# A change to a kernel

A Trainium2 kernel in raw Bass. Each change is traced through the code before it is run; then its result is given, and at the end why.

## The inputs

From the reference program:

~~~python
kernel_name = 'mk_xattn_ffn_d2_seqx_r8_9555c8'
~~~

The reference program's inputs, by name, type and shape:

~~~text
x: float32 [16, 128, 128]
ctx_1024: float32 [16, 77, 128]
L0_ffn_Wq: float32 [4, 128, 128]
L0_ffn_bq: float32 [4, 128]
L0_ffn_Wk: float32 [4, 128, 128]
L0_ffn_bk: float32 [4, 128]
L0_ffn_Wv: float32 [4, 128, 128]
L0_ffn_bv: float32 [4, 128]
L0_ffn_Wg1: float32 [128, 128]
L0_ffn_bg1: float32 [128]
L0_ffn_Wg2: float32 [128, 4]
L0_ffn_bg2: float32 [4]
L0_ffn_Wo: float32 [128, 128]
L0_ffn_bo: float32 [128]
L1_xattn_Wq: float32 [128, 128]
L1_xattn_Wk: float32 [128, 128]
L1_xattn_Wv: float32 [128, 128]
L1_xattn_Wo: float32 [128, 128]
L1_ffn_Wq: float32 [16, 128, 8]
L1_ffn_Wk: float32 [16, 128, 8]
L1_ffn_Wv: float32 [16, 128, 8]
L1_ffn_gate_W: float32 [128, 8]
L1_ffn_W1: float32 [8, 128, 512]
L1_ffn_b1: float32 [8, 512]
L1_ffn_W2: float32 [8, 512, 128]
L1_ffn_b2: float32 [8, 128]
L1_ffn_ln1_g: float32 [128]
L1_ffn_ln1_b: float32 [128]
L1_ffn_ln2_g: float32 [128]
L1_ffn_ln2_b: float32 [128]
~~~

## The kernel

This version passes the check below. Parts that the changes do not touch are left out, as marked.

~~~python
from contextlib import ExitStack
import numpy as np
import concourse.bass as bass
from concourse import mybir
F32 = mybir.dt.float32
F16 = mybir.dt.float16
ALU = mybir.AluOpType
ACT = mybir.ActivationFunctionType
X_AXIS = mybir.AxisListType.X
B, T, D, NKC = 16, 128, 128, 77
NH, HD = 16, 8
E0, E1, FF = 4, 8, 512
GROUP = 4
NS = 2
LANES = 2 * NS
SPS = GROUP // NS
W = SPS * T
NG = B // GROUP
CH = FF // 128
UNITS = E1 * CH
NQ = 4
NT = NH // NQ
VW = HD + 1
EPS = 1e-5
KEYS = {"B": T, "C": NKC, "D": T}
SCALE = {"B": HD ** -0.5, "C": HD ** -0.5, "D": D ** -0.5}
MASKED = -60000.0
PACK = (("ident", 128), ("w0", E0 * 3 * D), ("wg1", D), ("wo0", D), ("wq", D), ("wqp", D), ("wk", D), ("wkp", D),
        ("wv", D), ("wo1", D), ("dq", D), ("dk", D), ("dv", D), ("wg2", E0), ("gate", E1), ("bg1", 1),
        ("b0", 3 * E0), ("b1", UNITS), ("cos", T), ("sin", T), ("triL0", SPS * E0 * E0), ("triU0", SPS * E0 * E0),
        ("triL1", SPS * E1 * E1), ("triU1", SPS * E1 * E1))
PACK_AT, PACK_W = {}, 0
for _n, _w in PACK:
    PACK_AT[_n] = (PACK_W, PACK_W + _w)
    PACK_W += _w
ROWS = (("g1", D), ("b1", D), ("g2", D), ("b2", D), ("bg2", E0))
ROWS_AT, ROWS_W = {}, 0
for _n, _w in ROWS:
    ROWS_AT[_n] = (ROWS_W, ROWS_W + _w)
    ROWS_W += _w
HALF = (("ident16", 128), ("maskS", NT * T), ("maskST", NT * T), ("ones", NT * W), ("zeros", NT * W))
HALF_AT, HALF_W = {}, 0
for _n, _w in HALF:
    HALF_AT[_n] = (HALF_W, HALF_W + _w)
    HALF_W += _w
HOPS = (("ctxT", "A.xT", "A.s", "A.pT", "A.o", "B.xT", "B.hid", "B.lg", "B.qk", "B.v", "B.mt", "C.k", "C.v",
         "B.pv", "B.oT", "B.wo"),
        ("C.xT", "C.q", "C.mt", "C.pv", "C.oT", "C.wo",
         "D.xT", "D.qk", "D.v", "D.mt", "D.pv", "D.yT", "D.lg", "D.cT"))
NORMS = (("A", "B"), ("C", "D", "D2"))
LAYERS = (("B",), ("C", "D"))
UPP = SPS * NQ
LOW_DVE = (1, 3, 5)
BANKS, RING = 2, 4
STACK_DMAS = 3 * NT + 1
MAX_DMAS = NT
def way(half):
    def hop(t, name):
        return t, ("hop", name)
    def units(kind, t, L):
        return [(t + n * PITCH, (kind, L, n)) for n in range(UPP)]
    def exps(t, L):
        return (units("E", t, L) + units("PV", t + LAG, L)
                + [(t + PITCH * (n + 1) + 0.6, ("low", L, n)) for n in range(UPP)])
    def norm(t, n):
        return [(t, ("ln1", n)), (t + 2, ("ln2", n))]
    if half == 0:
        return ([(-4, ("load",)), hop(0, "ctxT")] + norm(0, "A")
                + [hop(3, "A.xT"), hop(4.5, "A.s"), hop(7, "A.pT"), hop(8.5, "A.o")] + norm(10, "B")
                + [hop(13, "B.xT"), hop(14.5, "B.hid"), hop(16, "B.lg"), hop(23, "B.qk"), (25, ("stack", "B")),
                   hop(26, "B.v")] + units("M", 37, "B") + [hop(46, "B.mt"), hop(48, "C.k"), hop(50, "C.v")]
                + exps(53, "B") + [hop(66, "B.pv"), hop(67.5, "B.oT"), hop(69, "B.wo")])
    return (norm(0, "C") + [hop(3, "C.xT"), hop(4.5, "C.q"), (8, ("stack", "C"))] + units("M", 19, "C")
            + [hop(28, "C.mt")] + exps(34, "C") + [hop(47, "C.pv"), hop(48.5, "C.oT"), hop(50, "C.wo")]
            + norm(51.5, "D") + [hop(54.5, "D.xT"), hop(56, "D.qk"), (58, ("stack", "D")), hop(59, "D.v")]
            + units("M", 70, "D") + [hop(79, "D.mt")] + exps(85, "D") + [hop(98, "D.pv")] + norm(99.5, "D2")
            + [(102.5, ("y",)), hop(104, "D.yT"), hop(105.5, "D.lg"), hop(109, "D.cT")])
def schedule():
    due = []
    for lane in range(LANES):
        for t, st in way(lane // NS):
            t += START[lane]
            due.append((t % PERIOD, lane // NS + int(t // PERIOD), (st[0], lane) + st[1:]))
    t = MOE_START
    due.append((t, 2, ("moe_start",)))
    for n in range(UNITS):
        due.append((t + (MOE_END - t) * (n + 0.5) / UNITS, 2, ("moe", n)))
    due.append((MOE_END, 2, ("moe_end",)))
    due.sort(key=lambda d: d[0])
    return [d[1:] for d in due]
PERIOD = 115.0
START = (7.0, 19.0, 0.0, 12.0)
PITCH = 1.0
LAG = 3.5
MOE_START, MOE_END = 8.5, 102.0
STEPS = schedule()
def numbers():
    counts = {"bank": 0, "E": 0, "low dve": 0, "low pool": 0}
    table = [{} for _ in range(NG)]
    for it in range(NG + 2):
        before = dict(counts)
        for age, st in STEPS:
            if 0 <= it - age < NG and st[0] in ("M", "E", "low"):
                kinds = {"M": ("bank",), "E": ("bank", "E"),
                         "low": ("low dve" if st[-1] in LOW_DVE else "low pool",)}[st[0]]
                for kind in kinds:
                    table[it - age][(kind,) + st] = counts[kind]
                    counts[kind] += 1
        if it == 2:
            per = {kind: counts[kind] - before[kind] for kind in counts}
    return table, per
NUMBERS, PER_ITERATION = numbers()
N_CONST = 7
LINKS = 102
def build(nc, x, ctx, pack, rows, half, w1, w2, b2, bo, out):
    with ExitStack() as stack:
        def sb(name, shape, dt=F32):
            return stack.enter_context(nc.sbuf_tensor(name, shape, dt))
        def sem(name):
            return stack.enter_context(nc.semaphore(name))
        def per_lane(make, name, *a):
            return [make(f"{name}{s}", *a) for s in range(LANES)]
        def first(make, name, *a):
            return [make(f"{name}{s}", *a) for s in range(NS)] + [None] * NS
        def second(make, name, *a):
            return [None] * NS + [make(f"{name}{s}", *a) for s in range(NS, LANES)]
# ... lines 127 to 136 left out
        neghalf = sb("neghalf", [128, GROUP])
        def P(name, rows_=128):
            a, b = PACK_AT[name]
            return pk[0:rows_, a:b]
        def R(name):
            a, b = ROWS_AT[name]
            return rw[:, a:b]
        def H(name):
            a, b = HALF_AT[name]
            return hf[:, a:b]
# ... lines 147 to 163 left out
        hid = first(sb, "hid", [128, SPS])
        hidw = first(sb, "hidw", [128, SPS, 128])
        lg = per_lane(sb, "lg", [128, SPS * E1])
# ... lines 167 to 182 left out
        hl = per_lane(sb, "hl", [128, 4, W], F16)
        hlC = first(sb, "hlC", [128, 4, W], F16)
        qk = per_lane(sb, "qk", [128, 2, NT, W], F16)
# ... lines 186 to 193 left out
        on = per_lane(sb, "on", [128, SPS, D])
        oT = per_lane(sb, "oT", [128, W])
# ... lines 196 to 202 left out
        yT = second(sb, "yT", [128, W])
        combT = second(sb, "combT", [E1, W])
        ring = RING * NT * T
        def in_ring(view):
            return view.rearrange("p (r w) -> p r w", r=RING)
# ... lines 208 to 223 left out
        bk = [stack.enter_context(nc.psum_tensor(f"bk{i}", [128, NT * T], F32)) for i in range(BANKS)]
        mb = [stack.enter_context(nc.psum_tensor(f"mb{i}", [128, 512], F32)) for i in range(LANES)]
        ub = stack.enter_context(nc.psum_tensor("ub", [128, GROUP * T], F32))
        db = stack.enter_context(nc.psum_tensor("db", [128, GROUP * D], F32))
        s_const = sem("s_const")
        s_w1hi, s_w1lo = sem("s_w1hi"), sem("s_w1lo")
        s_init_dve, s_init_pool = sem("s_init_dve"), sem("s_init_pool")
        s_ones = sem("s_ones")
        s_loaded = first(sem, "s_loaded")
        s_hop = per_lane(sem, "s_hop")
        s_read = per_lane(sem, "s_read")
        s_ve = per_lane(sem, "s_ve")
        s_rstd = per_lane(sem, "s_rstd")
        s_xn = per_lane(sem, "s_xn")
        s_nmA = first(sem, "s_nmA")
        s_hidw = first(sem, "s_hidw")
        s_lsub = per_lane(sem, "s_lsub")
        s_lexp = per_lane(sem, "s_lexp")
        s_wc = first(sem, "s_wc")
        s_qkf = first(sem, "s_qkf")
        s_hi = per_lane(sem, "s_hi")
        s_hl = per_lane(sem, "s_hl")
        s_stack = per_lane(sem, "s_stack")
        s_vhi = per_lane(sem, "s_vhi")
        s_m8 = per_lane(sem, "s_m8")
        s_max = per_lane(sem, "s_max")
        s_on = per_lane(sem, "s_on")
        s_xnb = second(sem, "s_xnb")
        s_y = second(sem, "s_y")
        s_base = second(sem, "s_base")
        s_comb = second(sem, "s_comb")
        s_full = [sem(f"s_full{i}") for i in range(BANKS)]
        s_free = [sem(f"s_free{i}") for i in range(BANKS)]
# ... lines 257 to 265 left out
        c_pool, c_poolF = sem("c_pool"), sem("c_poolF")
        def after(eng, s, value):
            if not (isinstance(value, int) and value <= 0):
                eng.wait_ge(s, value)
        def turn(lists, g, name):
            items = next(l for l in lists if name in l)
            return g * len(items) + items.index(name) + 1
        def hop(g, name):
            return turn(HOPS, g, name)
        def read(g, name):
            return hop(g, name) + 1
        def layer(g, L):
            return turn(LAYERS, g, L)
        def norm(g, N):
            return turn(NORMS, g, N)
        def values(s, L):
            return (vhiC[s % NS], vloC[s % NS]) if L == "C" else (vhi[s], vlo[s])
        def value_heads(t):
            return t[:, :, :, 0:HD].rearrange("p i h e -> p (i h) e")
        def bank_heads(bank, L):
            return bank[0:KEYS[L], 0:W].rearrange("p (n e) -> p n e", e=HD)
        def exp_unit(count, s, L, u):
            unit = ("E", s, L, u)
            return count("E", unit, RING)[0], count("E", unit)[1]
        def low_part(eng, count, st, done):
            _, s, L, u = st
            p, n = exp_unit(count, s, L, u)
            eng.wait_ge(s_exp, n + 1)
            nk = KEYS[L]
            eng.tensor_tensor(plo[0:nk, p, :], probs[0:nk, p, :], phi[0:nk, p, :], ALU.subtract
                              ).then_inc(done, 1)
        def run(eng, step, begin=None):
            def once(it):
                if begin:
                    begin(it)
                for age, st in STEPS:
                    if isinstance(it, int) and not 0 <= it - age < NG:
                        continue
                    def count(kind, unit, ring=1):
                        if isinstance(it, int):
                            n = NUMBERS[it - age][(kind,) + unit]
                            return n % ring, n // ring
                        n, per = NUMBERS[2 - age][(kind,) + unit], PER_ITERATION[kind]
                        assert NUMBERS[3 - age][(kind,) + unit] == n + per and per % ring == 0
                        return n % ring, it * (per // ring) + (n // ring - 2 * (per // ring))
                    step(it - age if age else it, count, st)
            for it in (0, 1):
                once(it)
            with eng.Fori(2, NG) as it:
                once(it)
            for it in (NG, NG + 1):
                once(it)
        block = stack.enter_context(nc.Block())
        @block.sync
        def _(sp):
            for dst, src in ((pk, pack), (hf, half), (w1f, w1), (w2f, w2), (b2f, b2), (bof, bo)):
                sp.dma_start(dst[:], src).then_inc(s_const, 16)
            sp.dma_start(rw[:], rows.partition_broadcast(128)).then_inc(s_const, 16)
            sp.wait_ge(s_const, N_CONST * 16)
            for s in range(LANES):
                sp.dma_start(qk[s][3:128:4, 1, :, :], H("ones")[0:32].rearrange("p (t w) -> p t w", t=NT)
                             ).then_inc(s_ones, 16)
            def step(g, count, st):
                kind = st[0]
                if kind == "load":
                    s = st[1]
                    after(sp, s_read[s], read(g - 1, "A.o"))
                    sp.sem_inc(s_passed[1], 1)
                    b0 = g * GROUP + s * SPS
                    sp.dma_start(xin[s][:], x[bass.ds(b0, SPS)].rearrange("b t d -> t b d")
                                 ).then_inc(s_loaded[s], 16)
                    sp.dma_start(cin[s][:], ctx[bass.ds(b0, SPS)].rearrange("b t d -> t b d")
                                 ).then_inc(s_loaded[s], 16)
                elif kind == "stack":
                    _, s, L = st
                    sp.wait_ge(s_hl[s], layer(g, L))
                    src = hlC[s - NS] if L == "C" else hl[s]
                    for t in range(NT):
                        rows_ = slice(32 * t, 32 * t + 32)
                        for r, pick in enumerate((src[rows_, 0:4:2, :], src[rows_, 0:4:3, :], src[rows_, 1:3, :])):
                            sp.dma_start(qk[s][r:128:4, :, t, :], pick).then_inc(s_stack[s], 16)
                    sp.dma_start(qk[s][3:128:4, 0, :, :], H("zeros")[0:32].rearrange("p (t w) -> p t w", t=NT)
                                 ).then_inc(s_stack[s], 16)
                elif kind == "hop" and st[2].endswith("mt"):
                    _, s, h = st
                    sp.wait_ge(s_read[s], read(g, h))
                    for t in range(NT):
                        sp.dma_start(qk[s][3:128:4, 0, t, :], mT[s][32 * t:32 * t + 32, :]
                                     ).then_inc(s_max[s], 16)
                elif kind == "moe_end":
                    sp.wait_ge(s_outb, g + 2)
                    sp.sem_inc(s_passed[1], 1)
                    sp.dma_start(out[bass.ds(g * GROUP, GROUP)].rearrange("b t d -> t b d"), outb[:]
                                 ).then_inc(s_store, 16)
            run(sp, step)
            sp.wait_ge(s_store, 1 + 16 * NG)
        @block.tensor
        def _(pe):
            mm = pe.matmul
            ident, ident16 = P("ident"), H("ident16")
            def hop_step(g, s, h):
                bank = mb[s]
                pe.wait_ge(s_read[s], hop(g, h))
                if h == "ctxT":
                    pe.wait_ge(s_loaded[s], 32 * (g + 1))
                    for i in range(SPS):
                        last = pe.transpose(bank[:, i * NKC:(i + 1) * NKC], cin[s][:, i, :], P("ident", NKC)[:, 0:NKC])
                elif h in ("A.xT", "B.xT", "C.xT", "D.xT"):
                    N = h[0]
                    pe.wait_ge(s_xn[s], norm(g, N))
                    src = xnD[s] if N == "D" else xn[s]
                    for i in range(SPS):
# ... lines 378 to 420 left out
                elif h.endswith("mt"):
                    pe.wait_ge(s_m8[s], layer(g, h[0]) * SPS)
                    half_bank = bank[:].bitcast(F16)
                    for i in range(SPS):
                        last = pe.transpose(half_bank[:, i * T:(i + 1) * T],
                                            m8[s][:, i, :, :].rearrange("p h e -> p (h e)"), ident16)
                elif h.endswith("oT"):
                    pe.wait_ge(s_on[s], layer(g, h[0]))
                    for i in range(SPS):
                        last = pe.transpose(bank[:, i * T:(i + 1) * T], on[s][:, i, :], ident)
# ... lines 431 to 445 left out
                    pe.wait_ge(s_comb[s], g + 1)
                    for i in range(SPS):
                        last = pe.transpose(bank[0:E1, i * T:(i + 1) * T], comb[:, (s - NS) * SPS + i, :], ident)
                last.then_inc(s_hop[s], 1)
            def stack_rows(s, n, q, t, i, width):
                return qk[s][32 * q:32 * q + 32, n, t, i * T:i * T + width]
            def weighted(g, count, s, L, u):
                i, q = divmod(u, NQ)
                if u == 0:
                    pe.wait_ge(s_read[s], hop(g, L + ".pv"))
                    if L == "C":
                        pe.wait_ge(s_read[s - NS], read(g, "C.v"))
                p, n = exp_unit(count, s, L, u)
                pe.wait_ge(s_exp, n + 1)
                if u in LOW_DVE:
                    pe.wait_ge(s_lodve, count("low dve", ("low", s, L, u))[1] + 1)
                else:
                    pe.wait_ge(s_lopool, count("low pool", ("low", s, L, u))[1] + 1)
                nk = KEYS[L]
                v_hi, v_lo = values(s, L)
                for t in range(NT):
                    h = NQ * t + q
                    o = mb[s][:, (i * NH + h) * VW:(i * NH + h + 1) * VW]
                    high, low = (e[0:nk, p, t * T:(t + 1) * T] for e in (phi, plo))
                    mm(o, high, v_hi[0:nk, i, h, :], start=True, stop=False)
                    mm(o, high, v_lo[0:nk, i, h, :], start=False, stop=False)
                    last = mm(o, low, v_hi[0:nk, i, h, :], start=False, stop=True)
                last.then_inc(s_pv, 1)
            def scores(g, count, st, q_first):
                _, s, L, u = st
                i, q = divmod(u, NQ)
                nk = KEYS[L]
                b, j = count("bank", st, BANKS)
                pe.wait_ge(s_free[b], j + 1)
                for t in range(NT):
                    qs, ks = stack_rows(s, 0, q, t, i, T), stack_rows(s, 1, q, t, i, nk)
                    o = bk[b][:, t * nk:(t + 1) * nk] if q_first else bk[b][0:nk, t * T:(t + 1) * T]
                    last = mm(o, qs if q_first else ks, ks if q_first else qs, start=L != "D" or t == 0,
                              stop=L != "D")
                if L == "D":
                    last = mm(bk[b][:], ident16, H("maskS" if q_first else "maskST"), start=False, stop=True)
                last.then_inc(s_full[b], 1)
            def down(g, k):
                e, c = divmod(k, CH)
                if c == 0:
                    pe.wait_ge(s_acc, g * (E1 + 1) + e + 2)
                pe.wait_ge(s_relu, g * UNITS + k + 2)
                for i in range(GROUP):
                    last = mm(db[:, i * D:(i + 1) * D], hT[:, k % 2, i * T:(i + 1) * T], w2f[:, k, :],
                              start=c == 0 and i == 0, stop=c == CH - 1, skip_group_check=True)
                last.then_inc(s_down, 1)
            def step(g, count, st):
                kind = st[0]
                if kind == "hop" and not st[2].endswith("pv"):
                    hop_step(g, st[1], st[2])
                elif kind == "M":
                    _, s, L, u = st
                    if u == 0:
                        pe.wait_ge(s_stack[s], layer(g, L) * 16 * STACK_DMAS)
                    scores(g, count, st, True)
                elif kind == "E":
                    _, s, L, u = st
                    if u == 0:
                        pe.wait_ge(s_max[s], layer(g, L) * 16 * MAX_DMAS)
                    scores(g, count, st, False)
                elif kind == "PV":
                    weighted(g, count, *st[1:])
                elif kind == "moe_start":
                    pe.wait_ge(s_acc, g * (E1 + 1) + 1)
                    for i in range(GROUP):
                        s = NS + i // SPS
                        if i % SPS == 0:
                            pe.wait_ge(s_read[s], read(g, "D.cT"))
                        last = mm(db[:, i * D:(i + 1) * D], combT[s][:, (i % SPS) * T:(i % SPS + 1) * T], b2f[:],
                                  start=True, stop=True)
                    last.then_inc(s_accinit, 1)
                    pe.wait_ge(s_y16, NS * (g + 1))
                elif kind == "moe":
                    k = st[1]
                    pe.wait_ge(s_relu, g * UNITS + k + 1)
                    a, b = k * 128, (k + 1) * 128
                    mm(ub[:], w1hi[:, a:b], yhi[:], start=True, stop=False)
                    mm(ub[:], w1hi[:, a:b], ylo[:], start=False, stop=False)
                    mm(ub[:], w1lo[:, a:b], yhi[:], start=False, stop=True).then_inc(s_up, 1)
                    if k:
                        down(g, k - 1)
                elif kind == "moe_end":
                    down(g, UNITS - 1)
            pe.wait_ge(s_const, N_CONST * 16)
            pe.wait_ge(s_w1lo, 1)
            pe.wait_ge(s_w1hi, 1)
            pe.wait_ge(s_init_dve, 1)
            pe.wait_ge(s_init_pool, 1)
            pe.wait_ge(s_ones, 16 * LANES)
            run(pe, step)
        @block.scalar
        def _(act):
            def hop_step(g, s, h):
                bank = mb[s]
                if h not in ("ctxT", "A.xT", "A.s", "A.pT", "C.v", "B.xT", "B.hid", "B.lg", "B.qk", "B.v", "B.mt",
                             "C.xT", "C.mt", "C.oT", "D.xT", "D.qk", "D.v", "D.mt", "D.yT", "D.lg"):
                    return
                if h in ("B.lg", "D.lg"):
                    n = SPS * (E0 if h == "B.lg" else E1)
                    act.wait_ge(s_lsub[s], g + 1)
                    act.activation(lexp[s][:, 0:n], lsub[s][:, 0:n], ACT.Exp).then_inc(s_lexp[s], 1)
                    return
                if h == "B.qk":
                    act.wait_ge(s_qkf[s], g + 1)
                    act.activation(hl[s][:, 0:4:2, :], qkf[s][:], ACT.Copy).then_inc(s_hi[s], 1)
                    return
                act.wait_ge(s_hop[s], hop(g, h))
                if h == "A.s":
                    act.wait_ge(s_nmA[s], g + 1)
                    for i in range(SPS):
                        last = act.activation(pA[s][:, i, :], bank[:, i * NKC:(i + 1) * NKC], ACT.Exp,
                                              bias=nmA[s][:, i:i + 1], accum_out=sumA[s][:, i:i + 1])
                elif h == "ctxT":
                    last = act.activation(ctxT[s][:], bank[:, 0:SPS * NKC], ACT.Copy)
                elif h == "B.xT":
                    for i in range(SPS):
                        last = act.activation(xnT[s][:, i * T:(i + 1) * T], bank[:, i * T:(i + 1) * T], ACT.Copy,
                                              accum_out=pooled[s][:, i:i + 1])
                elif h in ("A.xT", "C.xT", "D.xT"):
                    last = act.activation(xnT[s][:], bank[:, 0:W], ACT.Copy)
                elif h == "A.pT":
                    last = act.activation(pAT[s][:], bank[0:NKC, 0:W], ACT.Copy)
                elif h == "B.hid":
                    last = act.activation(hid[s][:], bank[:, 0:SPS], ACT.Relu, bias=P("bg1"), scale=1.0 / T)
                elif h in ("B.v", "D.v", "C.v"):
                    act.activation(value_heads(values(s, h[0])[0]), bank_heads(bank, h[0]), ACT.Copy
                                   ).then_inc(s_vhi[s], 1)
                    return
                elif h.endswith("mt"):
                    last = act.activation(mT[s][:], bank[:].bitcast(F16)[:, 0:W], ACT.Copy)
                elif h == "C.oT":
                    last = act.activation(oT[s][:], bank[:, 0:W], ACT.Copy)
                elif h == "D.qk":
                    act.activation(hl[s][:, 0:4:2, :], bank[:].rearrange("p (n w) -> p n w", n=2), ACT.Copy
                                   ).then_inc(s_hi[s], 1)
                    return
                elif h == "D.yT":
                    last = act.activation(yT[s][:], bank[:, 0:W], ACT.Copy)
                last.then_inc(s_read[s], 1)
            def step(g, count, st):
                kind = st[0]
                if kind == "hop":
                    hop_step(g, st[1], st[2])
                elif kind == "E":
                    _, s, L, u = st
                    nk = KEYS[L]
                    b, j = count("bank", st, BANKS)
                    p, n = exp_unit(count, s, L, u)
                    act.wait_ge(s_full[b], j + 1)
                    act.wait_ge(s_pv, n + 1)
                    act.activation(probs[0:nk, p, :], bk[b][0:nk, :], ACT.Exp, scale=SCALE[L]
                                   ).then_inc(s_free[b], 1)
                    act.wait_ge(s_free[b], j + 2)
                    act.activation(phi[0:nk, p, :], probs[0:nk, p, :], ACT.Copy).then_inc(s_exp, 1)
                elif kind == "moe":
                    k = st[1]
                    act.wait_ge(s_up, g * UNITS + k + 1)
                    act.wait_ge(s_down, g * UNITS + k + 1)
                    act.activation(hT[:, k % 2, :], ub[:], ACT.Relu, bias=P("b1")[:, k:k + 1]).then_inc(s_relu, 1)
            act.wait_ge(s_const, N_CONST * 16)
            act.wait_ge(s_init_dve, 1)
            run(act, step)
        @block.vector
        def _(dve):
            links = {"made": 0, "before": 0, "n": 0}
            def link(ins):
                links["n"] += 1
                ins.then_inc(c_dve, 1)
                dve.wait_ge(c_dve, links["before"] + links["n"])
            def top2(g, s, bank, E, dst, bias, triL, triU):
                n = SPS * E
                def v3(t):
                    return t[:, 0:n].rearrange("p (i e) -> p i e", i=SPS)
# ... lines 624 to 628 left out
                else:
                    ins = dve.tensor_copy(lg3, src)
                ins.then_inc(s_read[s], 1)
                dve.wait_ge(s_read[s], read(g, "B.lg" if E == E0 else "D.lg"))
                link(dve.tensor_reduce(lmax[s][:], lg3, X_AXIS, ALU.max))
                dve.tensor_tensor(sub3, lg3, lmax[s][:].unsqueeze(2).to_broadcast((128, SPS, E)),
# ... lines 635 to 653 left out
            def rope(g, s, h, n, hi, lo):
                bank = mb[s]
                dve.wait_ge(s_hop[s], hop(g, h))
                def v3(t):
                    return t[:, 0:SPS * n].rearrange("p (i w) -> p i w", i=SPS)
                cos = P("cos")[:, 0:n].unsqueeze(1).to_broadcast((128, SPS, n))
                sin = P("sin")[:, 0:n].unsqueeze(1).to_broadcast((128, SPS, n))
                dve.tensor_tensor(v3(rope1[s]), v3(bank), cos, ALU.mult)
                dve.tensor_tensor(v3(rope2[s]), bank[:, 256:256 + SPS * n].rearrange("p (i w) -> p i w", i=SPS), sin,
                                  ALU.mult).then_inc(s_read[s], 1)
                dve.wait_ge(s_read[s], read(g, h))
                link(dve.tensor_tensor(qkf[s][:, 0, 0:SPS * n], rope1[s][:, 0:SPS * n], rope2[s][:, 0:SPS * n],
                                          ALU.add))
                link(dve.tensor_copy(hi, v3(qkf[s][:, 0, :])))
                return dve.tensor_tensor(lo, v3(qkf[s][:, 0, :]), hi, ALU.subtract)
            def hop_step(g, count, s, h):
                bank = mb[s]
                halves = bank[:].rearrange("p (n w) -> p n w", n=2)
                if h == "A.s":
                    dve.wait_ge(s_hop[s], hop(g, h))
                    dve.tensor_reduce(nmA[s][:], bank[:, 0:SPS * NKC].rearrange("p (i k) -> p i k", i=SPS), X_AXIS,
                                      ALU.max, negate=True).then_inc(s_nmA[s], 1)
                elif h == "A.o":
                    dve.wait_ge(s_hop[s], hop(g, h))
                    link(dve.reciprocal(rinvA[s][:], sumA[s][:]))
                    for i in range(SPS):
                        last = dve.scalar_tensor_tensor(out=xs[s][:, i, :], in0=bank[:, i * D:(i + 1) * D],
                                                        scalar=rinvA[s][:, i:i + 1], in1=xin[s][:, i, :],
                                                        op0=ALU.mult, op1=ALU.add)
                    last.then_inc(s_read[s], 1)
                elif h == "C.k":
                    after(dve, s_stack[s + NS], layer(g - 1, "C") * 16 * STACK_DMAS)
                    k4 = hlC[s][:, 2:4, :].rearrange("p n (i w) -> p n i w", i=SPS)
                    link(rope(g, s, h, NKC, k4[:, 0, :, 0:NKC], k4[:, 1, :, 0:NKC]))
                elif h == "C.q":
                    q4 = hlC[s - NS][:, 0:2, :].rearrange("p n (i w) -> p n i w", i=SPS)
                    rope(g, s, h, T, q4[:, 0], q4[:, 1]).then_inc(s_hl[s], 1)
                elif h == "B.hid":
                    dve.wait_ge(s_read[s], read(g, h))
                    dve.tensor_copy(hidw[s][:], hid[s][:].unsqueeze(2).to_broadcast((128, SPS, 128))
                                    ).then_inc(s_hidw[s], 1)
                elif h == "B.lg":
                    dve.wait_ge(s_hop[s], hop(g, h))
                    link(top2(g, s, bank, E0, gw[s][:], R("bg2"), P("triL0"), P("triU0")))
                    w0 = P("w0").rearrange("p (e w) -> p e w", e=E0)
                    for e in range(E0):
# ... lines 700 to 707 left out
                        if e < E0 - 1:
                            link(ins)
                    ins.then_inc(s_wc[s], 1)
                    b0 = P("b0").rearrange("p (n e) -> p n e", n=3)
                    for n in range(3):
# ... lines 713 to 717 left out
                elif h == "B.qk":
                    dve.wait_ge(s_hop[s], hop(g, h))
                    dve.tensor_tensor(qkf[s][:].rearrange("p n (i w) -> p (n i) w", i=SPS),
                                      bank[:].rearrange("p (m w) -> p m w", w=T),
# ... lines 722 to 726 left out
                    dve.tensor_tensor(hl[s][:, 1:4:2, :], qkf[s][:], hl[s][:, 0:4:2, :], ALU.subtract
                                      ).then_inc(s_hl[s], 1)
                elif h == "D.qk":
                    dve.wait_ge(s_hi[s], g + 1)
# ... lines 731 to 776 left out
            def take_up(g, e):
                dve.wait_ge(s_down, g * UNITS + (e + 1) * CH + 2)
                for i in range(GROUP):
                    last = dve.scalar_tensor_tensor(out=acc[:, i, :], in0=db[:, i * D:(i + 1) * D],
                                                    scalar=comb[:, i, e:e + 1], in1=acc[:, i, :],
                                                    op0=ALU.mult, op1=ALU.add)
                last.then_inc(s_acc, 1)
                dve.wait_ge(s_acc, g * (E1 + 1) + e + 3)
            def norm_source(s, N):
                return {"A": xin[s], "B": xs[s], "C": xm[s - NS], "D": xs[s], "D2": on[s]}[N]
            def step(g, count, st):
                kind = st[0]
                if kind == "ln1":
# ... lines 790 to 796 left out
                    elif N == "C":
                        dve.wait_ge(s_read[s - NS], read(g, "B.wo"))
                    else:
                        dve.wait_ge(s_read[s], read(g, "C.wo"))
                    src = norm_source(s, N)
                    for i in range(SPS):
# ... lines 803 to 807 left out
                    link(ins)
                    dve.tensor_scalar(ve[s][:], mv[s][:, :, 1], EPS, None, ALU.add).then_inc(s_ve[s], 1)
                elif kind == "ln2":
                    _, s, N = st
                    dve.wait_ge(s_rstd[s], norm(g, N))
                    src = norm_source(s, N)
                    dst = {"D": xnD, "D2": z}.get(N, xn)[s]
# ... lines 815 to 818 left out
                elif kind == "y":
                    s = st[1]
                    dve.wait_ge(s_xn[s], norm(g, "D2"))
                    link(dve.tensor_tensor(zg[s][:], z[s][:], R("g1").unsqueeze(1).to_broadcast((128, SPS, D)),
                                              ALU.mult))
                    dve.wait_ge(s_xnb[s], g + 1)
                    dve.tensor_tensor(y[s][:], zg[s][:], xnb[s][:], ALU.add).then_inc(s_y[s], 1)
                elif kind == "M":
                    _, s, L, u = st
                    i, q = divmod(u, NQ)
                    nk = KEYS[L]
                    b, j = count("bank", st, BANKS)
                    dve.wait_ge(s_full[b], j + 1)
                    dve.tensor_reduce(negmax[s][:, i, q:NH:NQ], bk[b][:, 0:NT * nk].rearrange(
                        "p (t k) -> p t k", t=NT), X_AXIS, ALU.max, negate=True).then_inc(s_free[b], 1)
                    if q == NQ - 1:
                        dve.wait_ge(s_free[b], j + 2)
                        link(dve.tensor_copy(m8[s][:, i, :, 0], negmax[s][:, i, :]))
                        dve.tensor_tensor(m8[s][:, i, :, 1], negmax[s][:, i, :], m8[s][:, i, :, 0], ALU.subtract
                                          ).then_inc(s_m8[s], 1)
                elif kind == "low" and st[3] in LOW_DVE:
                    low_part(dve, count, st, s_lodve)
                elif kind == "hop":
                    hop_step(g, count, st[1], st[2])
                elif kind == "moe_start":
                    dve.wait_ge(s_accinit, g + 1)
                    dve.tensor_copy(acc[:].rearrange("p i d -> p (i d)"), db[:]).then_inc(s_acc, 1)
# ... lines 846 to 850 left out
                elif kind == "moe_end":
# ... lines 852 to 858 left out
                    link(ins)
                    dve.tensor_scalar(veF[:], mvF[:, :, 1], EPS, None, ALU.add).then_inc(s_veF, 1)
                    dve.wait_ge(s_rstdF, g + 1)
                    for i in range(GROUP):
                        last = dve.tensor_scalar(zF[:, i, :], acc[:, i, :], mvF[:, i, 0:1], rstdF[:, i:i + 1],
                                                 ALU.subtract, ALU.mult)
                    last.then_inc(s_zF, 1)
            def begin(it):
                if isinstance(it, int) and it == NG:
                    assert links["n"] == LINKS, links
                    links["made"] += (NG - 2) * LINKS
                else:
                    links["made"] += links["n"]
                links["before"] = links["made"] if isinstance(it, int) else it * LINKS + (links["made"] - 2 * LINKS)
                links["n"] = 0
# ... lines 874 to 893 left out
        def _(pool):
            pool.memset(neghalf[:], -0.5).then_inc(s_init_pool, 1)
            pool.wait_ge(s_init_pool, 1)
            pool.sem_inc(s_pv, RING)
            pool.sem_inc(s_relu, 1)
            pool.sem_inc(s_down, 2)
            pool.sem_inc(s_store, 1)
            pool.sem_inc(s_outb, 1)
            pool.wait_ge(s_const, N_CONST * 16)
            def step(g, count, st):
                kind = st[0]
                if kind == "ln1":
                    _, s, N = st
                    pool.wait_ge(s_ve[s], norm(g, N))
                    pool.tensor_tensor(rstd[s][:], ve[s][:], neghalf[:, 0:SPS], ALU.pow).then_inc(s_rstd[s], 1)
                elif kind == "stack" and st[2] == "D":
                    s = st[1]
                    pool.wait_ge(s_xn[s], norm(g, "D"))
                    pool.tensor_tensor(xnb[s][:], xnD[s][:], R("b1").unsqueeze(1).to_broadcast((128, SPS, D)),
                                       ALU.add).then_inc(s_xnb[s], 1)
                elif kind == "low" and st[3] not in LOW_DVE:
                    low_part(pool, count, st, s_lopool)
                elif kind == "y":
                    s = st[1]
                    pool.wait_ge(s_y[s], g + 1)
                    pool.wait_ge(s_read[s], read(g, "C.wo"))
                    pool.tensor_tensor(xy[s][:], xs[s][:], y[s][:], ALU.add).then_inc(c_pool, 1)
                    pool.wait_ge(c_pool, NS * g + s - NS + 1)
                    pool.wait_ge(s_outb, g + 1)
                    pool.tensor_tensor(base[s][:], xy[s][:], R("b2").unsqueeze(1).to_broadcast((128, SPS, D)),
                                       ALU.add).then_inc(s_base[s], 1)
                elif kind == "moe_end":
                    pool.wait_ge(s_veF, g + 1)
                    pool.tensor_tensor(rstdF[:], veF[:], neghalf[:], ALU.pow).then_inc(s_rstdF, 1)
                    pool.wait_ge(s_zF, g + 1)
                    pool.tensor_tensor(zgF[:], zF[:], R("g2").unsqueeze(1).to_broadcast((128, GROUP, D)),
                                       ALU.mult).then_inc(c_poolF, 1)
                    pool.wait_ge(c_poolF, g + 1)
                    pool.wait_ge(s_store, 16 * g + 1)
                    for s in range(NS):
                        pool.wait_ge(s_base[s + NS], g + 1)
                        a, b = s * SPS, (s + 1) * SPS
                        last = pool.tensor_tensor(outb[:, a:b, :], zgF[:, a:b, :], base[s + NS][:], ALU.add)
                    last.then_inc(s_outb, 1)
            run(pool, step)
def kernel(**inputs):
# ... lines 940 to 945 left out
    angle = np.outer(np.arange(T, dtype=f32), inv_freq).astype(f32)
    cos = np.tile(np.cos(angle).T, (2 * NH, 1)).astype(f32)
    sin = np.concatenate([-np.sin(angle).T, np.sin(angle).T])
    sin = np.tile(sin, (NH, 1)).astype(f32)
    low = np.tri(T, dtype=bool)
    mask = np.where(low, 0.0, MASKED).astype(np.float16)
    ones = np.zeros((128, NT * W), np.float16)
    ones[[i for i in range(32) if i % 8 < 2]] = 1.0
    half = {"ident16": np.eye(128, dtype=np.float16), "maskS": np.tile(mask, (1, NT)),
            "maskST": np.tile(mask.T, (1, NT)), "ones": ones, "zeros": np.zeros((128, NT * W), np.float16)}
    def tri(E, upper):
        m = np.triu(np.ones((E, E), f32), 1) if upper else np.tril(np.ones((E, E), f32), -1)
        return np.tile(m.reshape(1, -1), (128, SPS))
    w0 = np.stack([a[f"L0_ffn_W{n}"] for n in "qkv"], 2).transpose(1, 0, 2, 3).reshape(D, -1)
    b0 = np.stack([a[f"L0_ffn_b{n}"] for n in "qkv"], 0).transpose(2, 0, 1).reshape(D, -1)
    def heads(w):
        return w.transpose(1, 0, 2).reshape(D, D)
    pack = {"ident": np.eye(128, dtype=f32), "w0": w0, "wg1": a["L0_ffn_Wg1"], "wo0": a["L0_ffn_Wo"],
            "wq": a["L1_xattn_Wq"].T, "wqp": a["L1_xattn_Wq"][swap].T,
            "wk": a["L1_xattn_Wk"].T, "wkp": a["L1_xattn_Wk"][swap].T,
            "wv": a["L1_xattn_Wv"].T, "wo1": a["L1_xattn_Wo"].T,
            "dq": heads(a["L1_ffn_Wq"]), "dk": heads(a["L1_ffn_Wk"]), "dv": heads(a["L1_ffn_Wv"]),
            "wg2": a["L0_ffn_Wg2"], "gate": a["L1_ffn_gate_W"], "bg1": a["L0_ffn_bg1"].reshape(-1, 1), "b0": b0,
            "b1": a["L1_ffn_b1"].reshape(UNITS, 128).T, "cos": cos, "sin": sin,
# ... lines 970 to 983 left out
    args = {n: nc.dram_tensor(f"in_{n}", v.shape, mybir.dt.from_np(v.dtype), kind="ExternalInput").ap()
            for n, v in arrays.items()}
    out = nc.dram_tensor("out", (B, T, D), F32, kind="ExternalOutput").ap()
# ... lines 987 to 990 left out
~~~

## The check

Each version is built for the chip and then run in the instruction-level simulator with its race detector on. The run must end, and the outputs must be finite and agree with the reference within bounds. A version can fail by a data race, a semaphore race, a deadlock, NaN or inf, wrong values, a read of memory that it has not written, or a refusal by the build. The simulator fills memory that was never written with NaN and refuses most reads of bytes that still belong to an earlier tile.

## Change 1, to the kernel above

~~~diff
--- before.py
+++ after.py
@@ -27,7 +27,7 @@
 MASKED = -60000.0
 PACK = (("ident", 128), ("w0", E0 * 3 * D), ("wg1", D), ("wo0", D), ("wq", D), ("wqp", D), ("wk", D), ("wkp", D),
         ("wv", D), ("wo1", D), ("dq", D), ("dk", D), ("dv", D), ("wg2", E0), ("gate", E1), ("bg1", 1),
-        ("b0", 3 * E0), ("b1", UNITS), ("cos", T), ("sin", T), ("triL0", SPS * E0 * E0), ("triU0", SPS * E0 * E0),
+        ("b0", 3 * E0), ("ones", 1), ("b1", UNITS), ("cos", T), ("sin", T), ("triL0", SPS * E0 * E0), ("triU0", SPS * E0 * E0),
         ("triL1", SPS * E1 * E1), ("triU1", SPS * E1 * E1))
 PACK_AT, PACK_W = {}, 0
 for _n, _w in PACK:
@@ -38,7 +38,7 @@
 for _n, _w in ROWS:
     ROWS_AT[_n] = (ROWS_W, ROWS_W + _w)
     ROWS_W += _w
-HALF = (("ident16", 128), ("maskS", NT * T), ("maskST", NT * T), ("ones", NT * W), ("zeros", NT * W))
+HALF = (("ident16", 128), ("maskS", NT * T), ("maskST", NT * T), ("pick", 4 * 128))
 HALF_AT, HALF_W = {}, 0
 for _n, _w in HALF:
     HALF_AT[_n] = (HALF_W, HALF_W + _w)
@@ -52,7 +52,8 @@
 UPP = SPS * NQ
 LOW_DVE = (1, 3, 5)
 BANKS, RING = 2, 4
-STACK_DMAS = 3 * NT + 1
+STACKINGS = 4
+STACK_DVE = (1,)
 MAX_DMAS = NT
 def way(half):
     def hop(t, name):
@@ -64,17 +65,19 @@
                 + [(t + PITCH * (n + 1) + 0.6, ("low", L, n)) for n in range(UPP)])
     def norm(t, n):
         return [(t, ("ln1", n)), (t + 2, ("ln2", n))]
+    def stack(t, L):
+        return [(t + 0.8 * n, ("stack", L, n)) for n in range(STACKINGS)]
     if half == 0:
         return ([(-4, ("load",)), hop(0, "ctxT")] + norm(0, "A")
                 + [hop(3, "A.xT"), hop(4.5, "A.s"), hop(7, "A.pT"), hop(8.5, "A.o")] + norm(10, "B")
-                + [hop(13, "B.xT"), hop(14.5, "B.hid"), hop(16, "B.lg"), hop(23, "B.qk"), (25, ("stack", "B")),
-                   hop(26, "B.v")] + units("M", 37, "B") + [hop(46, "B.mt"), hop(48, "C.k"), hop(50, "C.v")]
-                + exps(53, "B") + [hop(66, "B.pv"), hop(67.5, "B.oT"), hop(69, "B.wo")])
-    return (norm(0, "C") + [hop(3, "C.xT"), hop(4.5, "C.q"), (8, ("stack", "C"))] + units("M", 19, "C")
-            + [hop(28, "C.mt")] + exps(34, "C") + [hop(47, "C.pv"), hop(48.5, "C.oT"), hop(50, "C.wo")]
-            + norm(51.5, "D") + [hop(54.5, "D.xT"), hop(56, "D.qk"), (58, ("stack", "D")), hop(59, "D.v")]
-            + units("M", 70, "D") + [hop(79, "D.mt")] + exps(85, "D") + [hop(98, "D.pv")] + norm(99.5, "D2")
-            + [(102.5, ("y",)), hop(104, "D.yT"), hop(105.5, "D.lg"), hop(109, "D.cT")])
+                + [hop(13, "B.xT"), hop(14.5, "B.hid"), hop(16, "B.lg"), hop(23, "B.qk")] + stack(25, "B")
+                + [hop(28, "B.v")] + units("M", 29, "B") + [hop(38, "B.mt"), hop(40, "C.k"), hop(42, "C.v")]
+                + exps(43, "B") + [hop(55.5, "B.pv"), hop(57, "B.oT"), hop(58.5, "B.wo")])
+    return (norm(0, "C") + [hop(3, "C.xT"), hop(4.5, "C.q")] + stack(7, "C") + units("M", 11, "C")
+            + [hop(20, "C.mt")] + exps(25, "C") + [hop(37.5, "C.pv"), hop(39, "C.oT"), hop(40.5, "C.wo")]
+            + norm(42, "D") + [hop(45, "D.xT"), hop(46.5, "D.qk")] + stack(48.5, "D") + [hop(51.5, "D.v")]
+            + units("M", 52, "D") + [hop(61, "D.mt")] + exps(66, "D") + [hop(78.5, "D.pv")] + norm(80, "D2")
+            + [(83, ("y",)), hop(84.5, "D.yT"), hop(86, "D.lg"), hop(90, "D.cT")])
 def schedule():
     due = []
     for lane in range(LANES):
@@ -100,8 +103,8 @@
     for it in range(NG + 2):
         before = dict(counts)
         for age, st in STEPS:
-            if 0 <= it - age < NG and st[0] in ("M", "E", "low"):
-                kinds = {"M": ("bank",), "E": ("bank", "E"),
+            if 0 <= it - age < NG and st[0] in ("stack", "M", "E", "low"):
+                kinds = {"stack": ("bank",), "M": ("bank",), "E": ("bank", "E"),
                          "low": ("low dve" if st[-1] in LOW_DVE else "low pool",)}[st[0]]
                 for kind in kinds:
                     table[it - age][(kind,) + st] = counts[kind]
@@ -228,7 +231,6 @@
         s_const = sem("s_const")
         s_w1hi, s_w1lo = sem("s_w1hi"), sem("s_w1lo")
         s_init_dve, s_init_pool = sem("s_init_dve"), sem("s_init_pool")
-        s_ones = sem("s_ones")
         s_loaded = first(sem, "s_loaded")
         s_hop = per_lane(sem, "s_hop")
         s_read = per_lane(sem, "s_read")
@@ -243,7 +245,6 @@
         s_qkf = first(sem, "s_qkf")
         s_hi = per_lane(sem, "s_hi")
         s_hl = per_lane(sem, "s_hl")
-        s_stack = per_lane(sem, "s_stack")
         s_vhi = per_lane(sem, "s_vhi")
         s_m8 = per_lane(sem, "s_m8")
         s_max = per_lane(sem, "s_max")
@@ -284,6 +285,8 @@
             return t[:, :, :, 0:HD].rearrange("p i h e -> p (i h) e")
         def bank_heads(bank, L):
             return bank[0:KEYS[L], 0:W].rearrange("p (n e) -> p n e", e=HD)
+        def stack_part(s, u):
+            return qk[s][:, u // 2, u % 2 * 2:u % 2 * 2 + 2, :].rearrange("p t w -> p (t w)")
         def exp_unit(count, s, L, u):
             unit = ("E", s, L, u)
             return count("E", unit, RING)[0], count("E", unit)[1]
@@ -322,9 +325,6 @@
                 sp.dma_start(dst[:], src).then_inc(s_const, 16)
             sp.dma_start(rw[:], rows.partition_broadcast(128)).then_inc(s_const, 16)
             sp.wait_ge(s_const, N_CONST * 16)
-            for s in range(LANES):
-                sp.dma_start(qk[s][3:128:4, 1, :, :], H("ones")[0:32].rearrange("p (t w) -> p t w", t=NT)
-                             ).then_inc(s_ones, 16)
             def step(g, count, st):
                 kind = st[0]
                 if kind == "load":
@@ -336,16 +336,6 @@
                                  ).then_inc(s_loaded[s], 16)
                     sp.dma_start(cin[s][:], ctx[bass.ds(b0, SPS)].rearrange("b t d -> t b d")
                                  ).then_inc(s_loaded[s], 16)
-                elif kind == "stack":
-                    _, s, L = st
-                    sp.wait_ge(s_hl[s], layer(g, L))
-                    src = hlC[s - NS] if L == "C" else hl[s]
-                    for t in range(NT):
-                        rows_ = slice(32 * t, 32 * t + 32)
-                        for r, pick in enumerate((src[rows_, 0:4:2, :], src[rows_, 0:4:3, :], src[rows_, 1:3, :])):
-                            sp.dma_start(qk[s][r:128:4, :, t, :], pick).then_inc(s_stack[s], 16)
-                    sp.dma_start(qk[s][3:128:4, 0, :, :], H("zeros")[0:32].rearrange("p (t w) -> p t w", t=NT)
-                                 ).then_inc(s_stack[s], 16)
                 elif kind == "hop" and st[2].endswith("mt"):
                     _, s, h = st
                     sp.wait_ge(s_read[s], read(g, h))
@@ -449,6 +439,21 @@
                 last.then_inc(s_hop[s], 1)
             def stack_rows(s, n, q, t, i, width):
                 return qk[s][32 * q:32 * q + 32, n, t, i * T:i * T + width]
+            def stacking(g, count, st):
+                _, s, L, u = st
+                n, t0 = u // 2, u % 2 * 2
+                if u == 0:
+                    pe.wait_ge(s_hl[s], layer(g, L))
+                src = hlC[s - NS] if L == "C" else hl[s]
+                b, j = count("bank", st, BANKS)
+                pe.wait_ge(s_free[b], j + 1)
+                for t in (t0, t0 + 1):
+                    rows_ = slice(32 * t, 32 * t + 32)
+                    for part in range(2):
+                        pick = H("pick")[rows_, (2 * n + part) * 128:(2 * n + part + 1) * 128]
+                        last = mm(bk[b][:, (t - t0) * W:(t - t0 + 1) * W], pick, src[rows_, 2 * n + part, :],
+                                  start=part == 0, stop=part == 1)
+                last.then_inc(s_full[b], 1)
             def weighted(g, count, s, L, u):
                 i, q = divmod(u, NQ)
                 if u == 0:
@@ -498,10 +503,14 @@
                 kind = st[0]
                 if kind == "hop" and not st[2].endswith("pv"):
                     hop_step(g, st[1], st[2])
+                elif kind == "stack":
+                    stacking(g, count, st)
                 elif kind == "M":
                     _, s, L, u = st
                     if u == 0:
-                        pe.wait_ge(s_stack[s], layer(g, L) * 16 * STACK_DMAS)
+                        for n in range(STACKINGS - BANKS, STACKINGS):
+                            b, j = count("bank", ("stack", s, L, n), BANKS)
+                            pe.wait_ge(s_free[b], j + 2)
                     scores(g, count, st, True)
                 elif kind == "E":
                     _, s, L, u = st
@@ -536,7 +545,6 @@
             pe.wait_ge(s_w1hi, 1)
             pe.wait_ge(s_init_dve, 1)
             pe.wait_ge(s_init_pool, 1)
-            pe.wait_ge(s_ones, 16 * LANES)
             run(pe, step)
         @block.scalar
         def _(act):
@@ -591,6 +599,15 @@
                 kind = st[0]
                 if kind == "hop":
                     hop_step(g, st[1], st[2])
+                elif kind == "stack" and st[3] not in STACK_DVE:
+                    _, s, L, u = st
+                    b, j = count("bank", st, BANKS)
+                    act.wait_ge(s_full[b], j + 1)
+                    if u < 2:
+                        ins = act.activation(stack_part(s, u), bk[b][:], ACT.Copy)
+                    else:
+                        ins = act.activation(stack_part(s, u), bk[b][:], ACT.Identity, bias=P("ones"))
+                    ins.then_inc(s_free[b], 1)
                 elif kind == "E":
                     _, s, L, u = st
                     nk = KEYS[L]
@@ -682,7 +699,6 @@
                                                         op0=ALU.mult, op1=ALU.add)
                     last.then_inc(s_read[s], 1)
                 elif h == "C.k":
-                    after(dve, s_stack[s + NS], layer(g - 1, "C") * 16 * STACK_DMAS)
                     k4 = hlC[s][:, 2:4, :].rearrange("p n (i w) -> p n i w", i=SPS)
                     link(rope(g, s, h, NKC, k4[:, 0, :, 0:NKC], k4[:, 1, :, 0:NKC]))
                 elif h == "C.q":
@@ -836,6 +852,10 @@
                         link(dve.tensor_copy(m8[s][:, i, :, 0], negmax[s][:, i, :]))
                         dve.tensor_tensor(m8[s][:, i, :, 1], negmax[s][:, i, :], m8[s][:, i, :, 0], ALU.subtract
                                           ).then_inc(s_m8[s], 1)
+                elif kind == "stack" and st[3] in STACK_DVE:
+                    b, j = count("bank", st, BANKS)
+                    dve.wait_ge(s_full[b], j + 1)
+                    dve.tensor_copy(stack_part(st[1], st[3]), bk[b][:]).then_inc(s_free[b], 1)
                 elif kind == "low" and st[3] in LOW_DVE:
                     low_part(dve, count, st, s_lodve)
                 elif kind == "hop":
@@ -906,7 +926,7 @@
                     _, s, N = st
                     pool.wait_ge(s_ve[s], norm(g, N))
                     pool.tensor_tensor(rstd[s][:], ve[s][:], neghalf[:, 0:SPS], ALU.pow).then_inc(s_rstd[s], 1)
-                elif kind == "stack" and st[2] == "D":
+                elif kind == "stack" and st[2:] == ("D", 0):
                     s = st[1]
                     pool.wait_ge(s_xn[s], norm(g, "D"))
                     pool.tensor_tensor(xnb[s][:], xnD[s][:], R("b1").unsqueeze(1).to_broadcast((128, SPS, D)),
@@ -949,10 +969,14 @@
     sin = np.tile(sin, (NH, 1)).astype(f32)
     low = np.tri(T, dtype=bool)
     mask = np.where(low, 0.0, MASKED).astype(np.float16)
-    ones = np.zeros((128, NT * W), np.float16)
-    ones[[i for i in range(32) if i % 8 < 2]] = 1.0
+    pick = np.zeros((128, 4, 128), np.float16)
+    for part, places in enumerate(((0, 1), (2,), (0, 2), (1,))):
+        for r in places:
+            for row in range(128):
+                pick[row, part, 4 * (row % 32) + r] = 1.0
+    ones = np.array([[float(p % 4 == 3 and p // 4 % HD < 2)] for p in range(128)], f32)
     half = {"ident16": np.eye(128, dtype=np.float16), "maskS": np.tile(mask, (1, NT)),
-            "maskST": np.tile(mask.T, (1, NT)), "ones": ones, "zeros": np.zeros((128, NT * W), np.float16)}
+            "maskST": np.tile(mask.T, (1, NT)), "pick": pick.reshape(128, -1)}
     def tri(E, upper):
         m = np.triu(np.ones((E, E), f32), 1) if upper else np.tril(np.ones((E, E), f32), -1)
         return np.tile(m.reshape(1, -1), (128, SPS))
@@ -960,7 +984,7 @@
     b0 = np.stack([a[f"L0_ffn_b{n}"] for n in "qkv"], 0).transpose(2, 0, 1).reshape(D, -1)
     def heads(w):
         return w.transpose(1, 0, 2).reshape(D, D)
-    pack = {"ident": np.eye(128, dtype=f32), "w0": w0, "wg1": a["L0_ffn_Wg1"], "wo0": a["L0_ffn_Wo"],
+    pack = {"ident": np.eye(128, dtype=f32), "ones": ones, "w0": w0, "wg1": a["L0_ffn_Wg1"], "wo0": a["L0_ffn_Wo"],
             "wq": a["L1_xattn_Wq"].T, "wqp": a["L1_xattn_Wq"][swap].T,
             "wk": a["L1_xattn_Wk"].T, "wkp": a["L1_xattn_Wk"][swap].T,
             "wv": a["L1_xattn_Wv"].T, "wo1": a["L1_xattn_Wo"].T,
~~~

### Trace

1. The hunks in order.
 - PACK gains `("ones", 1)`, so later pack columns move by one. HALF drops `ones` and `zeros` and gains `pick`, 512 wide.
 - `STACK_DMAS` goes; `STACKINGS = 4` and `STACK_DVE = (1,)` come in.
 - `way` gets four timed stack units per layer and new times for every later hop, M, E and PV group.
 - `numbers` counts stack units as users of the `bk` banks.
 - Semaphores `s_ones` and `s_stack` go, with their waits.
 - `stack_part` names a [128, 512] half of `qk[s][:, n]`.
 - SP loses its ones, stacking and zeros DMAs.
 - PE gains `stacking` (matmuls into `bk[b]`), and the M wait now uses `s_free`.
 - ACT evacuates units 0, 2, 3; DVE evacuates unit 1; C.k loses its wait; Pool computes xnb at unit 0.
 - The host builds `pick` and `ones`.

2. Is the stacking algebra the same? The old DMAs gave the q side rows r=0,1 from src 0 and r=2 from src 1. The k side had r=0,2 from src 2 and r=1 from src 3. The new places for parts 0..3 are (0,1), (2), (0,2), (1), written at column `4 * (row % 32) + r`. They match. No part fills r=3, so PSUM holds 0 there, which replaces the zeros DMA on the q side. On the k side the bias is 1 for `p % 4 == 3 and p // 4 % HD < 2`, the same partitions as 4i+3 with i%8<2. Closed.

3. Are the operands legal? `pick[rows_]` is fp16 with K=32, M=128; the moving operand is [32, 256] fp16; the output is 256 fp32 columns, two of which fill one bank of 512. ACT and DVE read PSUM and write fp16 to SBUF. `P("ones")` is a [128,1] fp32 bias. The lines that join the pack arrays are left out; by the printed lines the host supplies both new names.

4. Do the columns 77..127 of `hlC[s][:, 2:4]` hold data? C.k writes only `0:NKC`. The old DMAs read the same full range, and the check refuses unwritten reads, so the left-out initialisation must cover it. Any value there stays in its own column, and `stack_rows` takes width nk=77.

5. Bank use within a unit: t=t0 and t=t0+1 read partitions 32t, so they are different row tiles, and both write one bank with no wait between. The Trainium skill's PSUM page says that two TensorE writes from different row tiles into one bank × quadrant collide. Whether the simulator models this is not shown. This stays open as a possible fault.

6. Does the M wait cover units 0 and 1? It waits for units 2 and 3 at `s_free[b] >= j + 2`. Bank uses alternate, so by the time unit 3 is taken, the bank of unit 1 has been reused, and PE waited there for unit 1's release. Unit 0 is covered the same way. Closed.

7. The removed wait in C.k protected `hlC` against the previous group's stacking. Lane 2 stacks C at 7..9.4 and DVE handles its M units from 11, each after `s_full`. Lane 0's C.k is at 7+40=47 in the same iteration. TensorE matmuls complete in program order, so the DVE's own M wait covers it. Lanes 3 and 1: 19..21.4 against 59. Closed.

8. Bank counts: per iteration there are 96 M and E units and 24 stack units, 120 in all, even, so the assertion on `per % ring` holds. Each use has one `s_full` and one `s_free` increment. Closed.

9. The new times now. `START = (7.0, 19.0, 0.0, 12.0)`, `PERIOD = 115.0`, `PITCH = 1.0`, `LAG = 3.5` and RING 4 are untouched. E windows before: lane 0 at 60..67, lane 1 at 72..79, lane 2 at 34..41 and 85..92, lane 3 at 46..53 and 97..104. No two overlapped, and the last PV of lane 1 was at 82.5, before 85.
 After: lane 2 C 25..32, lane 3 C 37..44, lane 0 B 50..57, lane 1 B 19+43=62..69, lane 2 D 66..73, lane 3 D 78..85. Lanes 1 and 2 overlap at 66..69.

10. Can the exp ring carry two lanes at once? ACT does `act.wait_ge(s_pv, n + 1)`; Pool seeds `s_pv` with 4; each PV unit adds 1. So E number n needs n-3 PV units done. With one lane, E at time t needs the PV at t-4+3.5 = t-0.5, which comes earlier. With two lanes more E units fall inside the lag.

11. Run iteration 1, where lane 1 has group 1 and lanes 2 and 3 have group 0. Number from lane 1's first E unit, all earlier PV units being done (lane 0's last is at 60.5). Call lane 1's E units a0.., lane 2's D units b0.., and lane 3's D M units c0.., which start at 12+52=64.
 - 62 a0; 63 a1; 64 a2, c0; 65 a3, c1; 65.5 PV a0.
 - 66 a4 (n=4), b0 (n=5), c2; 66.5 PV a1.
 - 67 a5 (n=6), b1 (n=7), c3; 67.5 PV a2.
 Ties keep lane order, because the sort is stable.

12. PE and ACT by hand. n=4 needs one PV: a0, done. n=5 needs two: PV a1 at 66.5 follows c2 on PE, and c2 needs only the bank of a4, which ACT has released. PV a1 runs.
 At 67, a5 takes bank y, b1 takes bank x, and c3 takes bank y again, because bank numbers alternate. Before c3, `scores` does `pe.wait_ge(s_free[b], j + 1)`, met only when ACT has read a5. ACT's step for a5 waits for three PV units; only a0 and a1 are done. The third, PV a2, stands at 67.5, behind c3 in PE's stream. PE waits for ACT, ACT waits for PE.

13. Could something else release either side? `s_pv` is incremented only by `last.then_inc(s_pv, 1)` in `weighted` and by the seed. `s_free` for a5 comes only from that activation. MoE steps have age 2 and do not run in iteration 1. Each engine runs the same sorted STEPS, with no reordering of MATMULs. Does iteration 0 get this far? There lanes 2 and 3 are inactive and lanes 0 and 1 have disjoint E windows, so it goes through. The cycle closes in iteration 1 on any timing.

14. Weighing. The stacking arithmetic, the removed waits and the bank counts hold. The row-tile writes in one bank (step 5) are met earlier, but depend on whether the simulator models that collision. The cycle of step 12 follows from the printed waits on every schedule. The forecast is a hang in iteration 1: PE at lane 3's fourth D score unit, ACT at lane 1's sixth exp unit.

Verdict before the run: it deadlocks (chance of passing: 4 in 100).

### Result

The version failed with a data race.

~~~text
PsumBankConflict: PSUM bank conflict (core 0): PE WRITE(bk0) and the earlier PE WRITE(bk0) both use PSUM bank 0, partitions 0-31, and nothing orders them: the earlier instruction is PE instruction #31 and engine PE is only synchronized with PE instructions through #29. PSUM collision: two Tensor Engine matmuls from different row tiles (stationary operands at SBUF partitions 0 and 32, tiling mode 32x128) write the same PSUM bank quadrant (partitions 0-127 and 0-127) without ordering. The PE array runs different row tiles of one tiling mode concurrently; on trn2 this is NRT error 1004 (PSUM_COLLISION) at 4 or more fp32 columns per matmul and silently wrong sums at 1-2 columns.
Prior Instruction I-293 :  PE Matmult out=[dt.float32@bk0_set:[[512, 128], [1, 256]]] in=[dt.float16@hl0_set+256:[[1024, 32], [1, 256]], dt.float16@hf_set+1280:[[1664, 32], [1, 128]]] start_tensor_calc=False stop_tensor_calc=True tile_size=(32, 128) tile_position=(0, 0) 
Current Instruction I-294 :  PE Matmult out=[dt.float32@bk0_set+256:[[512, 128], [1, 256]]] in=[dt.float16@hl0_set+32768:[[1024, 32], [1, 256]], dt.float16@hf_set+54400:[[1664, 32], [1, 128]]] start_tensor_calc=True stop_tensor_calc=False tile_size=(32, 128) tile_position=(32, 0) 
~~~

## Trying a fix

Step 5 of the trace left this fault open. I-293 and I-294 are the last matmul of t=0 and the first of t=1: positions (0, 0) and (32, 0), both into bk0. PE is synchronized only through #29, so nothing orders #31.

~~~diff
--- before.py
+++ after.py
@@ -39,5 +39,5 @@
     ROWS_AT[_n] = (ROWS_W, ROWS_W + _w)
     ROWS_W += _w
-HALF = (("ident16", 128), ("maskS", NT * T), ("maskST", NT * T), ("pick", 4 * 128))
+HALF = (("ident16", 128), ("maskS", NT * T), ("maskST", NT * T), ("pick", NT * 4 * 128))
 HALF_AT, HALF_W = {}, 0
 for _n, _w in HALF:
@@ -93,5 +93,5 @@
     return [d[1:] for d in due]
 PERIOD = 115.0
-START = (7.0, 19.0, 0.0, 12.0)
+START = (23.0, 33.0, 19.5, 31.5)
 PITCH = 1.0
 LAG = 3.5
@@ -449,8 +449,8 @@
                 pe.wait_ge(s_free[b], j + 1)
                 for t in (t0, t0 + 1):
-                    rows_ = slice(32 * t, 32 * t + 32)
                     for part in range(2):
-                        pick = H("pick")[rows_, (2 * n + part) * 128:(2 * n + part + 1) * 128]
-                        last = mm(bk[b][:, (t - t0) * W:(t - t0 + 1) * W], pick, src[rows_, 2 * n + part, :],
+                        at = (4 * t + 2 * n + part) * 128
+                        pick = H("pick")[:, at:at + 128]
+                        last = mm(bk[b][:, (t - t0) * W:(t - t0 + 1) * W], pick, src[:, 2 * n + part, :],
                                   start=part == 0, stop=part == 1)
                 last.then_inc(s_full[b], 1)
@@ -970,9 +970,9 @@
     low = np.tri(T, dtype=bool)
     mask = np.where(low, 0.0, MASKED).astype(np.float16)
-    pick = np.zeros((128, 4, 128), np.float16)
+    pick = np.zeros((128, NT, 4, 128), np.float16)
     for part, places in enumerate(((0, 1), (2,), (0, 2), (1,))):
         for r in places:
             for row in range(128):
-                pick[row, part, 4 * (row % 32) + r] = 1.0
+                pick[row, row // 32, part, 4 * (row % 32) + r] = 1.0
     ones = np.array([[float(p % 4 == 3 and p // 4 % HD < 2)] for p in range(128)], f32)
     half = {"ident16": np.eye(128, dtype=np.float16), "maskS": np.tile(mask, (1, NT)),
~~~

Zero-padded picks make every stacking matmul span all 128 rows, so no row tiles differ; HALF returns to 3200 columns. The new START also removes step 12's cycle: E windows begin at 44.5, 56.5, 66, 76, 85.5, 97.5, none overlapping. It also puts lane 2's y at 102.5, after `moe_end`; at 83 Pool's `s_outb` wait precedes its own increment. Left-out waits on the moved steps are the main risk. Chance of passing: 77 in 100.

The patched version passed the check.

The run confirms the patch as a whole; it was not run on a chip. Full-height `pick` blocks cure the bank conflict: no wait is added, and stacking stays on PE. The price is 2048 `pick` columns in place of 512, mostly zeros. The new `START` was not run alone, and neither step 12's cycle nor the `s_outb` block was shown by a run.

## Why change 1 failed

The deciding rule is in the message and on the Trainium skill's PSUM page: different row tiles may not write one bank × quadrant at once, disjoint columns included. In-order completion of matmuls does not lift it. Before the change DMAs did the stacking; the 32-row matmuls of `scores` keep to one `q`, and so to one row tile, per use of a bank.

A chip would be harmed too: that page gives an error from 4 fp32 columns, and these matmuls write 256.

The trace in hindsight. Step 5 found the pair and the rule, then left it with "Whether the simulator models this is not shown". That was the wrong turn. The check runs a race detector, and a data race is the first failure that it lists. The loop `for t in (t0, t0 + 1)` with one `bk[b]` makes the pair certain.

Step 14 then ranked it below the hang of step 12, although it called the writes earlier. Unit 0 of the first stacking falls in iteration 0, while the cycle needs iteration 1.

The recount supports steps 9 to 13, but that hang was not run: the race came first, and the patched version moves `START`, so that the E windows no longer overlap.

The trace also passed over lane 2's `y`, moved to 83. For group 1 in iteration 2, Pool waits there on `s_outb` for an increment that it makes itself at `moe_end`, due at 102. Steps 2, 3, 6, 7 and 8 hold on the printed lines; step 4 rests on an initialisation that is not printed.

To carry over. When a change adds or moves matmuls that use row tiles of the PE array, such as these on 32-row slices, list each one's contraction start partition, output bank and output quadrants. Two different row tiles of one tiling mode on one bank × quadrant with nothing that orders them are a conflict, even on disjoint columns.
